# A change to a kernel

A Trainium2 kernel in raw Bass. Each change is traced through the code before it is run; then its result is given, and at the end why.

## The inputs

The reference program's inputs, by name, type and shape:

~~~text
x: float32 [8, 128, 128]
cond_512: float32 [8, 64]
L0_cond_W_dec: float32 [64, 3870]
L0_cond_b_dec: float32 [3870]
L0_cond_V: float32 [30, 128]
L0_ffn_q_w: float32 [128, 128]
L0_ffn_q_b: float32 [128]
L0_ffn_k_w: float32 [128, 64]
L0_ffn_k_b: float32 [64]
L0_ffn_v_w: float32 [128, 64]
L0_ffn_v_b: float32 [64]
L0_ffn_o_w: float32 [128, 128]
L0_ffn_o_b: float32 [128]
L0_ffn_router_w: float32 [128, 8]
L0_ffn_router_b: float32 [8]
L0_ffn_w1: float32 [8, 128, 256]
L0_ffn_b1: float32 [8, 256]
L0_ffn_w2: float32 [8, 256, 128]
L0_ffn_b2: float32 [8, 128]
L1_cond_k_aff_w: float32 [128, 64]
L1_cond_k_aff_b: float32 [128]
L1_cond_k_w: float32 [128, 128]
L1_cond_k_b: float32 [128]
L1_cond_o_aff_w: float32 [128, 64]
L1_cond_o_aff_b: float32 [128]
L1_cond_o_w: float32 [128, 128]
L1_cond_o_b: float32 [128]
L1_ffn_router_w: float32 [8, 128]
L1_ffn_w1: float32 [8, 128, 512]
L1_ffn_w2: float32 [8, 512, 128]
~~~

## The kernel

This version passes the check below. Parts that the changes do not touch are left out, as marked.

~~~python
from contextlib import ExitStack
import concourse.bass as bass
from concourse import mybir
BATCH, SEQ, D = 8, 128, 128
TOK = BATCH * SEQ
HALF = 512
HALVES = TOK // HALF
PER_HALF = HALF // SEQ
COND = 64
RANK = 30
HEADS, KPH = 16, 4
GROUPS = HEADS // 4
E = 8
CHUNKS = (256 // 128, 512 // 128)
H1, D1 = 16, D // 16
NEAR = H1 // 2 + 1
MOE_SCALE = 0.3
DEMOD_EPS = 1e-8
TOP_EPS = 1e-8
F32 = mybir.dt.float32
FR = mybir.dt.float32r
F16 = mybir.dt.float16
ALU = mybir.AluOpType
ACT = mybir.ActivationFunctionType
AX = mybir.AxisListType
def columns(*fields):
    at, found = 0, {}
    for name, width in fields:
        found[name] = (at, at + width)
        at += width
    return found, at
ROWS = 32
COND_AT, COND_W = columns(("cond", ROWS), ("ubias", 128), ("kaff", D), ("oaff", D), ("wdec", ROWS * D))
QKV = 3 * HEADS * KPH
PROJ_AT, PROJ_W = columns(("vt", 128), ("w", QKV), ("bias", QKV), ("one", 1), ("mq", 1), ("mk", 1), ("vrep", 128), ("ident", 128), ("spread", 128))
CONST_AT, CONST_W = columns(
    ("ident", 128), ("wk", D), ("wk_t", D), ("wo_t", D), ("kb", D), ("ow", D), ("rw0", E), ("rw1", E),
    ("rb", BATCH * E), ("rank", BATCH * E), ("b1", E * CHUNKS[0]), ("ob0", 1), ("ob1", 1))
JOBS = [(layer, e, half) for layer in range(2) for e in range(E) for half in range(HALVES)]
CHUNK_LIST = [(j, fc) for j, (layer, _, _) in enumerate(JOBS) for fc in range(CHUNKS[layer])]
FIRST_CHUNK = {j: c for c, (j, fc) in enumerate(CHUNK_LIST) if fc == 0}
# ... lines 42 to 50 stand in the diff
LAG = 2
def program(nc, cond_pack, proj_pack, x_t, const_pack, sel_pack, w_layer0, w_layer1, out):
    with ExitStack() as ctx:
        def sb(name, shape, dt=F32):
            return ctx.enter_context(nc.sbuf_tensor(name, shape, dt))
        def sem(name):
            return ctx.enter_context(nc.semaphore(name))
        bank = [ctx.enter_context(nc.psum_tensor(f"bank{i}", [128, 512], F32)) for i in range(8)]
        early = sb("early", [128, COND_W])
        condp = early[0:COND + 1, :]
        ao = early[:, 0:TOK]
        projp = sb("projp", [128, PROJ_W])
        g = sb("g", [128, 3, 512])
        cbs = sb("cbs", [128, 2, 512])
        xT = sb("xT", [128, TOK])
        const = sb("const", [128, CONST_W])
        selp = sb("selp", [16, E * 128 + 128])
        raw = sb("raw", [128, 2, 1024])
        def C(name):
            a, b = CONST_AT[name]
            return const[:, a:b]
        def PP(name):
            a, b = PROJ_AT[name]
            return projp[:, a:b]
        def CP(name):
# ... lines 76 to 80 left out
        sel = sb("sel", [16, E * 128], FR)
        probs = sb("probs", [128, 2, 4, 512])
        urows = probs[:, 0, 0:2, :].rearrange("p a b -> p (a b)")
        urep = sb("urep", [128, BATCH, 4, ROWS])
# ... lines 85 to 95 left out
        av = sb("av", [128, 2, SEQ])
        rz = sb("rz", [128, SEQ])
        newton = sb("newton", [128, SEQ])
        xhs = sb("xhs", [128, TOK])
        mo = sb("mo", [128, TOK])
        mo_hi = sb("mo_hi", [128, TOK], FR)
        mo_lo = sb("mo_lo", [128, TOK], FR)
        w_hi = sb("w_hi", [128, 3 * 1024], FR)
        w_lo = sb("w_lo", [128, 3 * 1024], FR)
        g_hi = sb("g_hi", [128, 3, 512], FR)
        g_lo = sb("g_lo", [128, 3, 512], FR)
        weighted = sb("weighted", [128, 2, 512])
        acc = xT
        x1 = sb("x1", [128, TOK])
        rt = sb("rt", [128, 8, BATCH, E])
        rs = sb("rs", [128, 8, BATCH, 1])
        parts = sb("parts", [128, BATCH, 2 * E], FR)
        comb_t = sb("comb_t", [16, HALVES, HALF], FR)
        style = sb("style", [128, 2, BATCH])
        style2 = sb("style2", [128, 2, BATCH])
        wsq = sb("wsq", [128, 2, D])
        demod_step = sb("demod_step", [128, 2 * BATCH])
        demod = sb("demod", [128, 2, BATCH])
        wmod = sb("wmod", [128, BATCH, D])
        kx2 = val[:, 0:4, :].rearrange("p a b -> p (a b)").rearrange("p (b c) -> p b c", b=BATCH)
        gram = val[:, 4:6, :].rearrange("p t (s h) -> p t s h", s=H1)
# ... lines 122 to 128 stand in the diff
            a = t[:, ...] if not isinstance(t, bass.AP) else t
            return bass.AP(tensor=a.tensor, offset=a.offset + first, ap=[list(a.ap[0]), *[list(x) for x in dims]])
        def u_copy(blk, n):
            return (urep[:, :, blk, :].rearrange("p b (c k) -> p b c k", c=4)[:, :, :, 4 * n:4 * n + 4],
                    view(bank[4 + n], 0, [[1, BATCH], [32, 4], [128, 4]]))
        ld_proj, ld_cond, ld_x, ld_const = sem("ld_proj"), sem("ld_cond"), sem("ld_x"), sem("ld_const")
        ld_w = [sem("ld_w_even"), sem("ld_w_odd")]
        stored = sem("stored")
        zeros_made, consts_made, sel_done = sem("zeros_made"), sem("consts_made"), sem("sel_done")
        wstack_mm, wstack_done = sem("wstack_mm"), sem("wstack_done")
        u_mm, u_rows, u_tr, u_done, u_copied = sem("u_mm"), sem("u_rows"), sem("u_tr"), sem("u_done"), sem("u_copied")
        style_mm, ubias_done, style_done = sem("style_mm"), sem("ubias_done"), sem("style_done")
        demod_mm, demod_log, demod_read, demod_done, diag_done = (
            sem("demod_mm"), sem("demod_log"), sem("demod_read"), sem("demod_done"), sem("diag_done"))
        wmod_mm, wmod_done, wsq_done = sem("wmod_mm"), sem("wmod_done"), sem("wsq_done")
        val_zero, val_clear, av_read, sums_mm = sem("val_zero"), sem("val_clear"), sem("av_read"), sem("sums_mm")
        t_mm, t_hi, t_done = sem("t_mm"), sem("t_hi"), sem("t_done")
        proj_mm, k_hi, k_done, v_done, hs_done = sem("proj_mm"), sem("k_hi"), sem("k_done"), sem("v_done"), sem("hs_done")
        q_mm, q_hi, s1_mm, mx_done = sem("q_mm"), sem("q_hi"), sem("s1_mm"), sem("mx_done")
        negm_mm, q_done, s2_mm, exp_done = sem("negm_mm"), sem("q_done"), sem("s2_mm"), sem("exp_done")
# ... lines 149 to 156 stand in the diff
            sem("cb_mm"), sem("cb_read"), sem("weighted_done"), sem("acc_done"), sem("x1_done"))
        kx_dup, far_sum = sem("kx_dup"), sem("far_sum")
        kx_mm, kx_done, sub_done, soft_exp, a_done, prod_near, prod_far = (
            sem("kx_mm"), sem("kx_done"), sem("sub_done"), sem("soft_exp"), sem("a_done"), sem("prod_near"), sem("prod_far"))
        att_mm, att_read = sem("att_mm"), sem("att_read")
        dve_chain, pool_chain = sem("dve_chain"), sem("pool_chain")
        block = ctx.enter_context(nc.Block())
        def weight_slot(k):
            return 512 * (k % 6) if k < E else 1024 * ((k - E + 1) % 3)
        def slot_free(k):
            if k < E:
                return k - 6 if k >= 6 else None
            return {0: 3, 1: 5, 2: 7}.get(k - E, k - 3)
        UNITS = [(kind, half, i) for half in range(HALVES)
                 for kind, n in (("k", GROUPS), ("v", half), ("hs", 1)) for i in range(n)]
        PROJ_BANKS = [3, 4, 5, 6, 7]
        def unit_free(u):
            kind = UNITS[u][0]
            n = sum(1 for x in UNITS[:u + 1] if x[0] == kind)
            return {"k": k_done, "v": v_done, "hs": hs_done}[kind], n
        @block.sync
        def _(sp):
            sp.dma_start(condp, cond_pack[:]).then_inc(ld_cond, 16)
            sp.dma_start(projp[:], proj_pack[:]).then_inc(ld_proj, 16)
            sp.dma_start(xT[:], x_t[:]).then_inc(ld_x, 16)
# ... lines 182 to 190 left out
            for half in range(HALVES):
                sp.wait_ge(acc_done, 2 * JOBS_PER_LAYER - HALVES + half + 1)
                sp.dma_start(out[:, half * HALF:(half + 1) * HALF],
                             x1[:, half * HALF:(half + 1) * HALF]).then_inc(stored, 16)
            sp.wait_ge(stored, 16 * HALVES)
        @block.tensor
        def _(pe):
            def mm(dst, lhs, rhs, start=True, stop=True, **kw):
                return nc.tensor.matmul(dst, lhs, rhs, start=start, stop=stop, **kw)
            def keep_warm(n, free_bank):
                for _ in range(n):
                    mm(free_bank[:], zeros[:, 0:128], zeros[:])
            pe.wait_ge(zeros_made, 1)
            keep_warm(WARM_UP, bank[7])
            pe.wait_ge(ld_cond, 16)
            a = COND_AT["wdec"][0]
            for n in range(2):
                for c in range(4):
                    m = mm(bank[1 + n][32 * c:32 * c + 32, :], CP("cond"),
# ... lines 210 to 212 left out
            mm(bank[0][:, 0:8], CP("ubias"), cond)
            mm(bank[0][:, 8:16], CP("kaff"), cond)
            mm(bank[0][:, 16:24], CP("oaff"), cond).then_inc(style_mm, 1)
            pe.wait_ge(ld_proj, 16)
            mm(bank[3][:, 0:QKV], PP("vt"), PP("w")).then_inc(wstack_mm, 1)
# ... lines 218 to 224 left out
            for b in range(BATCH):
                m = mm(bank[1 + b // PER_HALF][:, SEQ * (b % PER_HALF):SEQ * (b % PER_HALF + 1)],
                       urep[:, b, :, :].rearrange("p a b -> p (a b)"), xT[:, SEQ * b:SEQ * (b + 1)])
                if b % PER_HALF == PER_HALF - 1:
                    m.then_inc(t_mm, 1)
            pe.wait_ge(wstack_done, 1)
            for u, (kind, half, i) in enumerate(UNITS):
# ... lines 232 to 237 left out
                if kind == "k":
                    m = mm(dst[:], wst[:, 1, 128 * i:128 * (i + 1)], ts[:, tokens])
                elif kind == "v":
                    for b in range(BATCH):
                        m = mm(dst[:, 64 * b:64 * (b + 1)], ts[:, SEQ * b:SEQ * (b + 1)], wc[:, 128:192])
                else:
                    m = mm(dst[:], vst[:], ts[:, tokens])
# ... lines 245 to 247 left out
            for w in range(2):
                m = mm(bank[0][:, 32 + 8 * w:40 + 8 * w], wsq[:, w, :], style2[:, w, :])
            m.then_inc(demod_mm, 1)
            def queries(b):
                if b >= 2:
                    pe.wait_ge(q_done, b - 1)
                for G in range(GROUPS):
                    m = mm(bank[1 + b % 2][:, 128 * G:128 * (G + 1)], wst[:, 0, 128 * G:128 * (G + 1)],
                           ts[:, SEQ * b:SEQ * (b + 1)], start=G == 0, stop=False, skip_group_check=True)
                m.then_inc(q_mm, 1)
            def first_scores(b, r):
# ... lines 259 to 261 left out
                for G in range(GROUPS):
                    m = mm(bank[3 + r][:, 128 * G:128 * (G + 1)], hi16[rows, b % 2, 128 * G:128 * (G + 1)],
                           kop[rows, G, SEQ * b:SEQ * (b + 1)], tile_position=(32 * r, 0))
# ... lines 265 to 271 left out
            def minus_max(b):
                pe.wait_ge(mx_done, 4 * (b + 1))
                for G in range(GROUPS):
                    m = mm(bank[1 + b % 2][:, 128 * G:128 * (G + 1)], negm[:, b % 2, G, :], ident16[:],
                           start=False, stop=G == GROUPS - 1, skip_group_check=True)
                m.then_inc(negm_mm, 1)
            def sums(b, G):
                cols = slice(128 * G, 128 * (G + 1))
                for r in range(4):
                    h = 4 * G + r
                    m = mm(bank[7][32 * r:32 * r + 32, 0:SEQ], val[:, b, 32 * h:32 * h + 32],
# ... lines 283 to 286 left out
            def spread_sums(b):
# ... lines 288 to 290 left out
                mm(bank[0][:, 0:SEQ], PP("spread"), av[:, b % 2, :]).then_inc(sums_mm, 1)
            def output_projection(b):
                pe.wait_ge(ao_done, b + 1)
                pe.wait_ge(ld_const, 32)
                mm(bank[7][:, 0:SEQ], C("ow"), ao[:, SEQ * b:SEQ * (b + 1)]).then_inc(mo_mm, 1)
            def logits(layer, t):
                pe.wait_ge(mo_done, layer * BATCH + t + 1)
                m = mm(bank[LOGIT_BANK[layer]][:, E * t:E * (t + 1)], mo[:, SEQ * t:SEQ * (t + 1)], C(f"rw{layer}"))
# ... lines 299 to 301 left out
            for b in range(BATCH):
# ... lines 303 to 305 left out
                for r in range(4):
                    rows = slice(32 * r, 32 * r + 32)
                    for G in range(GROUPS):
                        m = mm(bank[3 + r][:, 128 * G:128 * (G + 1)], kop[rows, G, SEQ * b:SEQ * (b + 1)],
                               qop[rows, b % 2, 128 * G:128 * (G + 1)], tile_position=(32 * r, 0))
                    m.then_inc(s2_mm, 1)
                if b == 1:
                    pe.wait_ge(demod_done, 1)
                if b >= 1:
                    spread_sums(b - 1)
                if b >= 2:
                    output_projection(b - 2)
                if b + 1 < BATCH:
                    pe.wait_ge(q_hi, b + 2)
                    for r in range(4):
                        first_scores(b + 1, r)
                if b == 0:
                    pe.wait_ge(v_done, 1)
                if b >= 2:
                    pe.wait_ge(mo_done, b - 1)
                pe.wait_ge(exp_done, 4 * (b + 1))
                for G in range(GROUPS):
                    sums(b, G)
                    if b + 1 < BATCH and G == MAX_AFTER:
                        minus_max(b + 1)
            for t in range(BATCH - 2):
                logits(0, t)
            spread_sums(BATCH - 1)
            output_projection(BATCH - 2)
            logits(0, BATCH - 2)
# ... lines 336 to 355 stand in the diff
            def first_product(c):
                j, fc = CHUNK_LIST[c]
# ... lines 358 to 366 stand in the diff
                tokens = slice(half * HALF, (half + 1) * HALF)
                at = slots(k, fc, 1)
                dst = bank[1 + c % 3][:]
                mm(dst, w_hi[:, at], mo_hi[:, tokens], stop=False)
                mm(dst, w_hi[:, at], mo_lo[:, tokens], start=False, stop=False)
                mm(dst, w_lo[:, at], mo_hi[:, tokens], start=False).then_inc(h_mm, 1)
            def second_product(c):
                j, fc = CHUNK_LIST[c]
# ... lines 375 to 380 stand in the diff
                at = slots(k, n + fc, 1)
                dst = bank[(4, 7)[j % 2]][:]
                mm(dst, w_hi[:, at], g_hi[:, c % 3, :], start=fc == 0, stop=False)
                mm(dst, w_hi[:, at], g_lo[:, c % 3, :], start=False, stop=False)
# ... lines 385 to 411 stand in the diff
                m.then_inc(kx_mm, 1)
            def output(b):
                pe.wait_ge(att_read, b + 1)
                if b >= 2:
                    pe.wait_ge(mo_done, BATCH + b - 1)
                mm(bank[5 + b % 2][:, 0:SEQ], C("wo_t"), att_t[:, b % 2, :]).then_inc(mo_mm, 1)
            for b in range(BATCH):
                if b >= 2:
                    pe.wait_ge(att_read, b - 1)
                pe.wait_ge(far_sum, b + 1)
                for s in FAR_LEFT + NEAR_SLOTS:
                    if s == NEAR_SLOTS[0]:
                        pe.wait_ge(prod_near, b + 1)
                    m = mm(bank[3 + b % 2][:, 0:128], prod[:, b % 2, 128 * s:128 * (s + 1)], C("ident"),
                           start=s == FAR_LEFT[0], stop=s == NEAR_SLOTS[-1])
                m.then_inc(att_mm, 1)
                if b >= 1:
                    output(b - 1)
                if b >= 2:
                    logits(1, b - 2)
# ... lines 432 to 438 stand in the diff
            def activate(dst, src, func, **kw):
                return nc.scalar.activation(dst, src, func, **kw)
            nc.scalar.preload_act_table_set("natural_log_exp_and_others")
            act.wait_ge(u_mm, 2)
            activate(urows[:, 512:1024], bank[2][:], ACT.Copy).then_inc(u_rows, 1)
            act.wait_ge(u_tr, 8)
            for blk in range(4):
                ins = activate(*u_copy(blk, 1), ACT.Copy)
            ins.then_inc(u_copied, 1)
            act.wait_ge(ubias_done, 1)
            for b in range(BATCH):
                if b % PER_HALF == 0:
                    act.wait_ge(t_mm, b // PER_HALF + 1)
                activate(ts[:, SEQ * b:SEQ * (b + 1)],
                         bank[1 + b // PER_HALF][:, SEQ * (b % PER_HALF):SEQ * (b % PER_HALF + 1)],
                         ACT.Identity, bias=ubias[:, b:b + 1]).then_inc(t_hi, 1)
            nk = 0
            for u, (kind, half, i) in enumerate(UNITS):
                src = bank[PROJ_BANKS[u % len(PROJ_BANKS)]][:]
                if kind == "hs":
                    continue
                act.wait_ge(proj_mm, u + 1)
                if kind == "k":
                    if nk >= 2:
                        act.wait_ge(k_done, nk - 1)
                    activate(hi16[:, nk % 2, :], src, ACT.Copy).then_inc(k_hi, 1)
                    nk += 1
                else:
                    act.wait_ge(val_clear, 1)
                    for G in range(GROUPS):
                        ins = activate(view(val[:], (128 + KPH) * G, [[512, BATCH], [32, 4], [1, KPH]]),
                                       view(src, 4 * KPH * G, [[HEADS * KPH, BATCH], [KPH, 4], [1, KPH]]), ACT.Copy)
                    ins.then_inc(v_done, 1)
            def query_parts(b):
                act.wait_ge(q_mm, b + 1)
                if b < 2:
                    act.wait_ge(k_done, GROUPS * HALVES)
                else:
                    act.wait_ge(q_done, b - 1)
                activate(hi16[:, b % 2, :], bank[1 + b % 2][:], ACT.Copy).then_inc(q_hi, 1)
            def first_output(b):
                act.wait_ge(mo_mm, b + 1)
                activate(mo[:, SEQ * b:SEQ * (b + 1)], bank[7][:, 0:SEQ], ACT.Identity, bias=C("ob0")).then_inc(mo_done, 1)
            def read_values(b):
# ... lines 483 to 485 left out
                activate(av[:, b % 2, :], bank[7][:, 0:SEQ], ACT.Copy).then_inc(av_read, 1)
            def inverse_sums(b):
# ... lines 488 to 490 left out
                activate(rz[:], bank[0][:, 0:SEQ], ACT.Ln).then_inc(log_done, 1)
                act.wait_ge(log_done, b + 1)
                activate(rz[:], rz[:], ACT.Exp, scale=-1.0).then_inc(inv_done, 1)
# ... lines 494 to 496 left out
            activate(flat, bank[0][:, 32:48], ACT.Ln, bias=eps[:]).then_inc(demod_log, 1)
            act.wait_ge(demod_log, 1)
            activate(flat, flat, ACT.Exp, scale=-0.5).then_inc(demod_read, 1)
            for b in range(BATCH):
                if b + 1 < BATCH:
                    query_parts(b + 1)
                if b >= 1:
                    read_values(b - 1)
                for r in range(4):
                    act.wait_ge(s2_mm, 4 * b + r + 1)
                    if b >= 2 and r == 0:
                        act.wait_ge(av_mm, b - 1)
                    activate(probs[:, b % 2, r, :], bank[3 + r][:], ACT.Exp,
                             scale=float(KPH) ** -0.5).then_inc(exp_done, 1)
                if b >= 2:
                    first_output(b - 2)
                if b >= 1:
                    inverse_sums(b - 1)
            read_values(BATCH - 1)
            inverse_sums(BATCH - 1)
            first_output(BATCH - 2)
            def soft(q):
                act.wait_ge(sub_done, q + 1)
                pair = amat[:, q % 2, :, :, :].rearrange("p t s h -> p (t s h)")
                activate(pair, pair, ACT.Exp, scale=float(D1) ** -0.5).then_inc(soft_exp, 1)
            def block_output(b):
                act.wait_ge(mo_mm, BATCH + b + 1)
                activate(mo[:, SEQ * b:SEQ * (b + 1)], bank[5 + b % 2][:, 0:SEQ],
                         ACT.Identity, scale=demod[:, 1, b:b + 1], bias=C("ob1")).then_inc(mo_done, 1)
# ... lines 526 to 534 stand in the diff
                    _, e, half = JOBS[j]
                    act.wait_ge(h_mm, c + 1)
                    if c >= 3:
                        act.wait_ge(lo_done, c - 2)
                    a = CONST_AT["b1"][0] + CHUNKS[0] * e + fc
                    bias = dict(bias=const[:, a:a + 1]) if layer == 0 else {}
                    activate(g[:, c % 3, :], bank[1 + c % 3][:], ACT.Gelu, **bias).then_inc(gelu_done, 1)
# ... lines 542 to 560 stand in the diff
                rows = kx2[:, half * PER_HALF:(half + 1) * PER_HALF, :]
                activate(rows[:, :, 128:256], rows[:, :, 0:128], ACT.Copy).then_inc(kx_dup, 1)
                if half == 0:
                    soft(0)
            for b in range(BATCH):
                if b % 2 == 0 and b + 2 < BATCH:
                    soft(b // 2 + 1)
                act.wait_ge(att_mm, b + 1)
                if b >= 2:
                    act.wait_ge(mo_mm, BATCH + b - 1)
                activate(att_t[:, b % 2, :], bank[3 + b % 2][:, 0:128], ACT.Copy,
                         scale=style[:, 1, b:b + 1]).then_inc(att_read, 1)
                if b >= 1:
# ... lines 574 to 581 stand in the diff
            v = nc.vector
            linked = [0]
            def link(ins):
                ins.then_inc(dve_chain, 1)
                linked[0] += 1
                dve.wait_ge(dve_chain, linked[0])
            v.memset(zeros[:], 0.0).then_inc(zeros_made, 1)
            v.memset(negm[:], 0.0)
            v.memset(eps[:], DEMOD_EPS)
            link(v.memset(wst[:].bitcast(F32), 0.0))
            dve.wait_ge(u_mm, 1)
            v.tensor_copy(urows[:, 0:512], bank[1][:]).then_inc(u_rows, 1)
            dve.wait_ge(ld_proj, 16)
            dve.wait_ge(wstack_mm, 1)
            link(v.tensor_tensor(wfull[:], bank[3][:, 0:QKV], PP("bias"), ALU.add))
            v.tensor_copy(ident16[:], PP("ident")).then_inc(consts_made, 1)
            dve.wait_ge(u_tr, 8)
            for blk in range(4):
                ins = v.tensor_copy(*u_copy(blk, 0))
            ins.then_inc(u_done, 1)
            dve.wait_ge(style_mm, 1)
            v.tensor_copy(ubias[:], bank[0][:, 0:8]).then_inc(ubias_done, 1)
            link(v.tensor_copy(style[:].rearrange("p w b -> p (w b)"), bank[0][:, 8:24]))
            v.tensor_tensor(style2[:], style[:], style[:], ALU.mult).then_inc(style_done, 1)
            v.tensor_copy(wc[:], wfull[:])
            link(v.tensor_copy(vst[:], PP("vrep")))
            for rows in (slice(32, 64), slice(96, 128)):
                v.tensor_tensor(vst[rows, :], PP("vrep")[rows, :], vst[rows, :].bitcast(F32), ALU.subtract)
                ins = v.tensor_tensor(wc[rows, :], wfull[rows, :], wc[rows, :].bitcast(F32), ALU.subtract)
            link(ins)
# ... lines 612 to 615 left out
            for b in range(BATCH):
                dve.wait_ge(t_hi, PER_HALF * (b // PER_HALF + 1))
                cols = slice(SEQ * b, SEQ * (b + 1))
                ins = v.scalar_tensor_tensor(
                    ts[64:128, cols], bank[1 + b // PER_HALF][64:128, SEQ * (b % PER_HALF):SEQ * (b % PER_HALF + 1)],
                    ubias[64:128, b:b + 1], ts[64:128, cols].bitcast(F32), ALU.add, ALU.subtract)
                if b % PER_HALF == PER_HALF - 1:
                    ins.then_inc(t_done, 1)
            nk = 0
            for u, (kind, half, i) in enumerate(UNITS):
                src = bank[PROJ_BANKS[u % len(PROJ_BANKS)]][:]
                tokens = slice(half * HALF, (half + 1) * HALF)
                if kind == "k":
                    nk += 1
                    dve.wait_ge(k_hi, nk)
                    v.scalar_tensor_tensor(kop[:, i, tokens], hi16[:, (nk - 1) % 2, :], PP("mk"), src,
                                           ALU.mult, ALU.add).then_inc(k_done, 1)
                elif kind == "hs":
                    dve.wait_ge(proj_mm, u + 1)
                    v.tensor_tensor(xhs[:, tokens], src, xT[:, tokens], ALU.add).then_inc(hs_done, 1)
            def normalise(b):
                dve.wait_ge(inv_done, b + 1)
                link(v.tensor_tensor(newton[:], bank[0][:, 0:SEQ], rz[:], ALU.mult))
                link(v.scalar_tensor_tensor(newton[:], newton[:], 2.0, rz[:], ALU.subtract, ALU.mult))
                v.scalar_tensor_tensor(ao[:, SEQ * b:SEQ * (b + 1)], av[:, b % 2, :], -1.0, newton[:],
                                       ALU.mult, ALU.mult).then_inc(ao_done, 1)
            def split_output(layer, half):
                tokens = slice(half * HALF, (half + 1) * HALF)
                dve.wait_ge(mo_done, layer * BATCH + PER_HALF * (half + 1))
                link(v.tensor_copy(mo_hi[:, tokens], mo[:, tokens]))
                v.tensor_tensor(mo_lo[:, tokens], mo[:, tokens], mo_hi[:, tokens].bitcast(F32),
                                ALU.subtract).then_inc(mo_split, 1)
            def demodulation():
                flat = demod[:].rearrange("p w b -> p (w b)")
                dve.wait_ge(demod_read, 1)
                link(v.tensor_tensor(demod_step[:], flat, flat, ALU.mult))
                link(v.scalar_tensor_tensor(demod_step[:], bank[0][:, 32:48], DEMOD_EPS, demod_step[:], ALU.add, ALU.mult))
                link(v.tensor_scalar(demod_step[:], demod_step[:], -0.5, 1.5, ALU.mult, ALU.add))
                v.tensor_tensor(flat, flat, demod_step[:], ALU.mult).then_inc(demod_done, 1)
                dve.wait_ge(demod_done, 1)
                for b in range(BATCH):
                    ins = v.tensor_scalar(diag[:, b, :], PP("ident"), demod[:, 0, b:b + 1], None, ALU.mult)
                ins.then_inc(diag_done, 1)
            for b in range(BATCH):
                for r in range(4):
                    dve.wait_ge(s1_mm, 4 * b + r + 1)
                    if b >= 2 and r == 0:
                        dve.wait_ge(negm_mm, b - 1)
                    v.tensor_reduce(negm[:, b % 2, :, 32 * r + 16:32 * r + 17],
                                    bank[3 + r][:].rearrange("p (g t) -> p g t", g=GROUPS),
                                    AX.X, ALU.max, negate=True).then_inc(mx_done, 1)
                dve.wait_ge(negm_mm, b + 1)
                dve.wait_ge(q_hi, b + 1)
                v.scalar_tensor_tensor(qop[:, b % 2, :], hi16[:, b % 2, :], PP("mq"), bank[1 + b % 2][:],
# ... lines 670 to 682 stand in the diff
                top, inv, most, second, total = (rs[:, i, :, :] for i in (0, 1, 2, 3, 4))
                src = bank[LOGIT_BANK[layer]][:, 0:BATCH * E].rearrange("p (t e) -> p t e", t=BATCH)
                rank = C("rank").rearrange("p (t e) -> p t e", t=BATCH)
                def pick(dst, values, largest):
                    link(v.tensor_tensor(key, values, largest.to_broadcast(wide), ALU.is_equal))
                    link(v.tensor_tensor(key, key, rank, ALU.mult))
                    link(v.tensor_reduce(most, key, AX.X, ALU.max))
                    link(v.tensor_tensor(dst, key, most.to_broadcast(wide), ALU.is_equal))
                dve.wait_ge(rt_mm, layer + 1)
                if layer == 0:
                    link(v.tensor_tensor(logits, src, C("rb").rearrange("p (t e) -> p t e", t=BATCH), ALU.add))
                else:
                    link(v.tensor_copy(logits, src))
                link(v.tensor_reduce(top, logits, AX.X, ALU.max))
# ... lines 697 to 720 stand in the diff
                if j >= 2:
# ... lines 722 to 746 stand in the diff
                tokens = slice(half * HALF, (half + 1) * HALF)
                dve.wait_ge(acc_done, JOBS_PER_LAYER - HALVES + half + 1)
                v.scalar_tensor_tensor(x1[:, tokens], acc[:, tokens], MOE_SCALE, xhs[:, tokens],
                                       ALU.mult, ALU.add).then_inc(x1_done, 1)
            def keys(half):
                dve.wait_ge(kx_mm, half + 1)
                v.tensor_tensor(kx2[:, half * PER_HALF:(half + 1) * PER_HALF, 0:128],
                                bank[1 + half][:].rearrange("p (t c) -> p t c", t=PER_HALF),
                                view(C("kb"), 0, [[0, PER_HALF], [1, 128]]), ALU.add).then_inc(kx_done, 1)
            def mark(ins):
                ins.then_inc(dve_chain, 1)
                linked[0] += 1
                return linked[0]
            def head_products(q):
                pair = kx2[:, 2 * q:2 * q + 2, :]
                dve.wait_ge(kx_dup, q // 2 + 1)
                return mark(v.tensor_tensor(dots.rearrange("p (t s c) -> p t s c", t=2, s=NEAR),
                                            view(pair, 0, [[256, 2], [0, NEAR], [1, 128]]),
                                            view(pair, 0, [[256, 2], [D1, NEAR], [1, 128]]), ALU.mult))
            def near_scores(q, done):
                dve.wait_ge(dve_chain, done)
                return mark(v.tensor_reduce(gram[:, :, 0:NEAR, 0:H1],
                                            dots.rearrange("p (t s h d) -> p t s h d", t=2, s=NEAR, h=H1), AX.X, ALU.add))
            def double_heads(q, done):
# ... lines 771 to 776 left out
            def maxima(q, done):
                dve.wait_ge(dve_chain, done)
                return mark(v.tensor_reduce(small[:, q % 2, 0, :, :], gram[:, :, :, 0:H1].rearrange("p t s h -> p t h s"),
                                            AX.X, ALU.max))
            def less_maximum(q, done):
# ... lines 782 to 784 left out
                v.tensor_tensor(amat[:, q % 2, :, :, :], gram[:, :, :, 0:H1],
                                view(small[:, q % 2, 0, :, :], 0, [[H1, 2], [0, H1], [1, H1]]),
                                ALU.subtract).then_inc(sub_done, 1)
            def exponentials_sum(q):
                dve.wait_ge(soft_exp, q + 1)
                return mark(v.tensor_reduce(small[:, q % 2, 1, :, :], amat[:, q % 2, :, :, :].rearrange("p t s h -> p t h s"),
                                            AX.X, ALU.add))
# ... lines 792 to 831 left out
            split_output(1, 0)
# ... lines 833 to 835 left out
        def _(pool):
# ... lines 837 to 840 left out
            def split_weights(k):
# ... lines 842 to 845 left out
                if slot_free(k) is not None:
                    pool.wait_ge(y_mm, END_CHUNK[slot_free(k) * HALVES + HALVES - 1])
# ... lines 848 to 850 left out
                p.tensor_tensor(w_lo[:, at], raw[:, k % 2, 0:width], w_hi[:, at].bitcast(F32),
                                ALU.subtract).then_inc(w_done, 1)
            def accumulate(j):
                layer, _, half = JOBS[j]
                total = acc if layer == 0 else x1
                tokens = slice(half * HALF, (half + 1) * HALF)
                pool.wait_ge(weighted_done, j + 1)
                if j >= 1:
                    pool.wait_ge(acc_done, j)
                p.tensor_tensor(total[:, tokens], total[:, tokens], weighted[:, j % 2, :], ALU.add).then_inc(acc_done, 1)
            def layer_of_experts(layer):
                for e in range(E):
# ... lines 863 to 867 left out
                    for half in range(HALVES):
                        accumulate(k * HALVES + half)
            for k in range(6):
                split_weights(k)
                if k == 0:
                    pool.wait_ge(ld_const, 32)
                    for w, name in enumerate(("wk_t", "wo_t")):
                        p.tensor_tensor(wsq[:, w, :], C(name), C(name), ALU.mult).then_inc(wsq_done, 1)
            pool.wait_ge(acc_init, HALVES)
            layer_of_experts(0)
            split_weights(E + 1)
            for b in range(BATCH):
# ... lines 880 to 888 left out
                first, second = (prod[:, i, 128 * n:128 * (n + 3)] for n in (NEAR, NEAR + 3))
                p.tensor_tensor(first, first, second, ALU.add).then_inc(far_sum, 1)
            pool.wait_ge(kx_mm, HALVES)
            layer_of_experts(1)
def kernel(**inputs):
# ... lines 894 to 942 left out
    sel = np.zeros((2, E, E, 128), f32)
    for e in range(E):
        sel[:, e, e] = 1.0
    sel_pack = np.concatenate([sel.reshape(16, E * 128), np.tile(t["L0_ffn_b2"], (2, 1))], 1)
# ... lines 947 to 964 left out
    return np.ascontiguousarray(r.results[0]["out_t"].T).reshape(BATCH, SEQ, D)
~~~

## The check

Each version is built for the chip and then run in the instruction-level simulator with its race detector on. The run must end, and the outputs must be finite and agree with the reference within bounds. A version can fail by a data race, a semaphore race, a deadlock, NaN or inf, wrong values, a read of memory that it has not written, or a refusal by the build. The simulator fills memory that was never written with NaN and refuses most reads of bytes that still belong to an earlier tile. The race detector takes semaphore waits and drains, with what follows from them, as order. Queue order serves between TensorE's matmuls and transposes, except in the row-tile case below; on another engine it does not order a compute instruction's write after an earlier compute instruction's read, whatever the distance. It also counts as data races, when nothing orders them, two engines on one PSUM bank and 32-partition quadrant, reads included; two matmuls from different row tiles of one tiling mode into one bank and quadrant; and two Pool instructions in which different Q7 cores both read or both write the same 16 partitions, the cores being counted from each operand's start partition. A wait on an engine's compute instruction covers its earlier compute instructions. Most reads of SBUF or PSUM bytes last written under another tensor's name are refused, padding included.

## Change 1, to the kernel above

~~~diff
--- before.py
+++ after.py
@@ -42,9 +42,10 @@
 END_CHUNK = {j: c + 1 for c, (j, fc) in enumerate(CHUNK_LIST)}
 JOBS_PER_LAYER = E * HALVES
 WARM_UP = 14
-B2_AFTER = (4, 6)
-ROUTING_FILL = 12
-LOGIT_BANK = (3, 7)
+B2_AFTER = (5, 6)
+LOGIT_BANK = (6, 7)
+ROUTE_AFTER = (5, 7)
+WMOD_AFTER = (20, 24)
 MAX_AFTER = 1
 NEAR_SLOTS = list(range(NEAR))
 FAR_LEFT = list(range(NEAR, NEAR + 3)) + list(range(NEAR + 6, H1))
@@ -122,7 +123,7 @@
         amat = val[:, 6:8, :].rearrange("p i (t s h) -> p i t s h", t=2, s=H1)
         dots = early[:, 0:2 * NEAR * D]
         att_t = early[:, 2 * NEAR * D:2 * NEAR * D + 2 * SEQ].rearrange("p (i c) -> p i c", i=2)
-        diag = g[:, 0:2, :].rearrange("p a b -> p (a b)").rearrange("p (b c) -> p b c", b=BATCH)
+        diag = urep[:].rearrange("p b a r -> p b (a r)")
         prod = probs[:, :, :, :].rearrange("p i a b -> p i (a b)")
         small = sb("small", [128, 2, 2, 2, H1])
         def view(t, first, dims):
@@ -149,8 +150,8 @@
         av_mm, log_done, inv_done, ao_done = sem("av_mm"), sem("log_done"), sem("inv_done"), sem("ao_done")
         mo_mm, mo_done, mo_split = sem("mo_mm"), sem("mo_done"), sem("mo_split")
         rt_mm, rt_sub, rt_exp, parts_done = sem("rt_mm"), sem("rt_sub"), sem("rt_exp"), sem("parts_done")
-        parts_tr, comb_done, comb_two, b2_mm, acc_init = (
-            sem("parts_tr"), sem("comb_done"), sem("comb_two"), sem("b2_mm"), sem("acc_init"))
+        parts_tr, comb_done, b2_mm, acc_init = (
+            sem("parts_tr"), sem("comb_done"), sem("b2_mm"), sem("acc_init"))
         w_done, h_mm, gelu_done, hi_done, lo_done, y_mm = (
             sem("w_done"), sem("h_mm"), sem("gelu_done"), sem("hi_done"), sem("lo_done"), sem("y_mm"))
         cb_mm, cb_read, weighted_done, acc_done, x1_done = (
@@ -336,20 +337,26 @@
             output_projection(BATCH - 1)
             logits(0, BATCH - 1)
             def route(layer):
-                if layer == 0:
-                    pe.wait_ge(diag_done, 1)
-                    for b in range(BATCH):
-                        m = mm(bank[5 + b // PER_HALF][:, SEQ * (b % PER_HALF):SEQ * (b % PER_HALF + 1)],
-                               C("wk"), diag[:, b, :])
-                    m.then_inc(wmod_mm, 1)
-                pe.wait_ge(rt_exp, layer + 1)
-                keep_warm(ROUTING_FILL, bank[4])
                 pe.wait_ge(parts_done, layer + 1)
                 for half in range(HALVES):
                     for t in range(PER_HALF):
-                        m = nc.tensor.transpose(bank[(0, 7)[half]][0:16, 128 * t:128 * (t + 1)],
+                        m = nc.tensor.transpose(bank[(0, 6)[half]][0:16, 128 * t:128 * (t + 1)],
                                                 parts[:, half * PER_HALF + t, :].bitcast(F32), C("ident"))
                     m.then_inc(parts_tr, 1)
+            def broadcast(j):
+                _, e, half = JOBS[j]
+                if j >= 2:
+                    pe.wait_ge(cb_read, j - 1)
+                mm(bank[5 + j % 2][:], sel[:, 128 * e:128 * (e + 1)], comb_t[:, half, :]).then_inc(cb_mm, 1)
+            def modulated_keys(half):
+                if half == 0:
+                    pe.wait_ge(diag_done, 1)
+                    pe.wait_ge(acc_init, HALVES)
+                else:
+                    pe.wait_ge(wmod_done, half)
+                for b in range(half * PER_HALF, (half + 1) * PER_HALF):
+                    m = mm(bank[0][:, SEQ * (b % PER_HALF):SEQ * (b % PER_HALF + 1)], C("wk"), diag[:, b, :])
+                m.then_inc(wmod_mm, 1)
             def slots(k, first, count):
                 base = weight_slot(k) + 128 * first
                 return slice(base, base + 128 * count)
@@ -358,9 +365,8 @@
                 layer, e, half = JOBS[j]
                 k = layer * E + e
                 if fc == 0:
-                    if j >= 2:
-                        pe.wait_ge(cb_read, j - 1)
-                    mm(bank[5 + j % 2][:], sel[:, 128 * e:128 * (e + 1)], comb_t[:, half, :]).then_inc(cb_mm, 1)
+                    if e == 0:
+                        pe.wait_ge(mo_split, layer * HALVES + half + 1)
                     pe.wait_ge(w_done, k + 1)
                 if c >= 3:
                     pe.wait_ge(hi_done, c - 2)
@@ -375,6 +381,8 @@
                 layer, e, half = JOBS[j]
                 k = layer * E + e
                 n = CHUNKS[layer]
+                if fc == 0 and e > 0:
+                    broadcast(j)
                 if fc == 0 and j >= 2:
                     pe.wait_ge(weighted_done, j - 1)
                 pe.wait_ge(lo_done, c + 1)
@@ -385,27 +393,29 @@
                 mm(dst, w_lo[:, at], g_hi[:, c % 3, :], start=False, stop=fc == n - 1).then_inc(y_mm, 1)
             def experts(layer):
                 first, end = FIRST_CHUNK[layer * JOBS_PER_LAYER], END_CHUNK[(layer + 1) * JOBS_PER_LAYER - 1]
-                pe.wait_ge(mo_split, HALVES * (layer + 1))
-                pe.wait_ge(comb_done, layer + 1)
-                pe.wait_ge(comb_two, layer + 1)
-                pe.wait_ge(wmod_done, 1)
-                pe.wait_ge(sel_done, 1)
                 for c in range(first, end + LAG):
                     if c < end:
                         first_product(c)
                     if c - LAG >= first:
                         second_product(c - LAG)
+                    if c == first + ROUTE_AFTER[layer]:
+                        route(layer)
+                        pe.wait_ge(sel_done, 1)
+                        pe.wait_ge(comb_done, HALVES * (layer + 1))
+                        broadcast(layer * JOBS_PER_LAYER)
+                        broadcast(layer * JOBS_PER_LAYER + 1)
+                    if layer == 0 and c in WMOD_AFTER:
+                        modulated_keys(WMOD_AFTER.index(c))
                     if layer == 0 and c in B2_AFTER:
                         half = B2_AFTER.index(c)
                         if half == 1:
                             pe.wait_ge(acc_init, 1)
                         mm(bank[0][:], selp[:, E * 128:], comb_t[:, half, :].bitcast(F32)).then_inc(b2_mm, 1)
-            route(0)
             experts(0)
             for half in range(HALVES):
                 pe.wait_ge(x1_done, half + 1)
                 if half == 0:
-                    pe.wait_ge(wmod_done, 1)
+                    pe.wait_ge(wmod_done, HALVES)
                 for b in range(half * PER_HALF, (half + 1) * PER_HALF):
                     m = mm(bank[1 + half][:, SEQ * (b % PER_HALF):SEQ * (b % PER_HALF + 1)],
                            x1[:, SEQ * b:SEQ * (b + 1)], wmod[:, b, :])
@@ -432,7 +442,6 @@
             output(BATCH - 1)
             logits(1, BATCH - 2)
             logits(1, BATCH - 1)
-            route(1)
             experts(1)
         @block.scalar
         def _(act):
@@ -526,9 +535,6 @@
             def routing(layer):
                 act.wait_ge(rt_sub, layer + 1)
                 activate(rt[:, 1, :, :], rt[:, 0, :, :], ACT.Exp).then_inc(rt_exp, 1)
-            def second_weights(layer):
-                act.wait_ge(parts_tr, HALVES * (layer + 1))
-                activate(comb_t[:, 1, :], bank[7][0:16, :], ACT.Copy).then_inc(comb_two, 1)
             def experts(layer):
                 for c in range(FIRST_CHUNK[layer * JOBS_PER_LAYER], END_CHUNK[(layer + 1) * JOBS_PER_LAYER - 1]):
                     j, fc = CHUNK_LIST[c]
@@ -542,19 +548,19 @@
                     if c >= 3:
                         act.wait_ge(y_mm, c - 2)
                     activate(g_hi[:, c % 3, :], bank[1 + c % 3][:], ACT.Gelu, **bias).then_inc(hi_done, 1)
+                    if layer == 0 and c in WMOD_AFTER:
+                        half = WMOD_AFTER.index(c)
+                        act.wait_ge(wmod_mm, half + 1)
+                        for b in range(half * PER_HALF, (half + 1) * PER_HALF):
+                            ins = activate(wmod[:, b, :], bank[0][:, SEQ * (b % PER_HALF):SEQ * (b % PER_HALF + 1)],
+                                           ACT.Copy, scale=style[:, 0, b:b + 1])
+                        ins.then_inc(wmod_done, 1)
                     if layer == 0 and c in B2_AFTER:
                         half = B2_AFTER.index(c)
                         act.wait_ge(b2_mm, half + 1)
                         activate(acc[:, half * HALF:(half + 1) * HALF], bank[0][:], ACT.Copy).then_inc(acc_init, 1)
             first_output(BATCH - 1)
             routing(0)
-            act.wait_ge(wmod_mm, 1)
-            for b in range(BATCH):
-                ins = activate(wmod[:, b, :], bank[5 + b // PER_HALF][:, SEQ * (b % PER_HALF):SEQ * (b % PER_HALF + 1)],
-                               ACT.Copy, scale=style[:, 0, b:b + 1])
-            ins.then_inc(wmod_done, 1)
-            nc.scalar.preload_act_table_set("gelu_and_others")
-            second_weights(0)
             experts(0)
             for half in range(HALVES):
                 act.wait_ge(kx_done, half + 1)
@@ -574,8 +580,6 @@
                     block_output(b - 1)
             block_output(BATCH - 1)
             routing(1)
-            nc.scalar.preload_act_table_set("gelu_and_others")
-            second_weights(1)
             experts(1)
         @block.vector
         def _(dve):
@@ -670,13 +674,14 @@
                                        ALU.mult, ALU.add).then_inc(q_done, 1)
                 if b == 0:
                     demodulation()
+                if b == BATCH - 2:
+                    split_output(0, 0)
                 if b >= 2:
                     normalise(b - 2)
             dve.wait_ge(ld_const, 32)
             v.tensor_copy(sel[:], selp[:, 0:E * 128]).then_inc(sel_done, 1)
             normalise(BATCH - 2)
             normalise(BATCH - 1)
-            split_output(0, 0)
             def routing(layer):
                 wide = [128, BATCH, E]
                 logits, p, one, key, two, rest = (rt[:, i, :, :] for i in (2, 1, 3, 4, 5, 6))
@@ -697,24 +702,35 @@
                 v.tensor_tensor(rt[:, 0, :, :], logits, top.to_broadcast(wide), ALU.subtract).then_inc(rt_sub, 1)
                 split_output(layer, 1)
                 dve.wait_ge(rt_exp, layer + 1)
-                link(v.tensor_reduce(total, p, AX.X, ALU.add))
+                first = FIRST_CHUNK[layer * JOBS_PER_LAYER]
+                v.tensor_reduce(total, p, AX.X, ALU.add)
                 link(v.tensor_reduce(top, p, AX.X, ALU.max))
                 pick(one, p, top)
+                lower_part(first)
                 link(v.scalar_tensor_tensor(rest, one, -2.0, p, ALU.mult, ALU.add))
                 link(v.tensor_reduce(second, rest, AX.X, ALU.max))
+                lower_part(first + 1)
                 pick(two, rest, second)
+                lower_part(first + 2)
                 link(v.tensor_tensor(one, one, two, ALU.add))
                 v.tensor_tensor(one, one, p, ALU.mult)
                 link(v.tensor_tensor(inv, top, second, ALU.add))
                 if layer == 0:
                     link(v.scalar_tensor_tensor(inv, total, TOP_EPS, inv, ALU.mult, ALU.add))
                 link(v.reciprocal(inv, inv))
+                lower_part(first + 3)
                 link(v.tensor_tensor(one, one, inv.to_broadcast(wide), ALU.mult))
                 link(v.tensor_copy(parts[:, :, 0:E], one))
                 v.tensor_tensor(parts[:, :, E:2 * E], one, parts[:, :, 0:E].bitcast(F32),
                                 ALU.subtract).then_inc(parts_done, 1)
-                dve.wait_ge(parts_tr, layer * HALVES + 1)
-                v.tensor_copy(comb_t[:, 0, :], bank[0][0:16, :]).then_inc(comb_done, 1)
+                for c in range(first + 4, first + ROUTE_AFTER[layer]):
+                    lower_part(c)
+                for half in range(HALVES):
+                    dve.wait_ge(parts_tr, layer * HALVES + half + 1)
+                    v.tensor_copy(comb_t[:, half, :], bank[(0, 6)[half]][0:16, :]).then_inc(comb_done, 1)
+                broadcast_read(layer * JOBS_PER_LAYER)
+                broadcast_read(layer * JOBS_PER_LAYER + 1)
+                weigh(layer * JOBS_PER_LAYER)
             def weigh(j):
                 dve.wait_ge(y_mm, END_CHUNK[j])
                 dve.wait_ge(cb_read, j + 1)
@@ -722,25 +738,29 @@
                     dve.wait_ge(acc_done, j - 1)
                 v.tensor_tensor(weighted[:, j % 2, :], bank[(4, 7)[j % 2]][:], cbs[:, j % 2, :],
                                 ALU.mult).then_inc(weighted_done, 1)
+            def lower_part(c):
+                dve.wait_ge(gelu_done, c + 1)
+                dve.wait_ge(hi_done, c + 1)
+                if c >= 3:
+                    dve.wait_ge(y_mm, c - 2)
+                v.tensor_tensor(g_lo[:, c % 3, :], g[:, c % 3, :], g_hi[:, c % 3, :].bitcast(F32),
+                                ALU.subtract).then_inc(lo_done, 1)
+            def broadcast_read(j):
+                dve.wait_ge(cb_mm, j + 1)
+                if j >= 2:
+                    dve.wait_ge(weighted_done, j - 1)
+                v.tensor_copy(cbs[:, j % 2, :], bank[5 + j % 2][:]).then_inc(cb_read, 1)
             def experts(layer):
-                first, end = FIRST_CHUNK[layer * JOBS_PER_LAYER], END_CHUNK[(layer + 1) * JOBS_PER_LAYER - 1]
-                for c in range(first, end + LAG):
+                first_job = layer * JOBS_PER_LAYER
+                first, end = FIRST_CHUNK[first_job], END_CHUNK[first_job + JOBS_PER_LAYER - 1]
+                for c in range(first + ROUTE_AFTER[layer], end + LAG):
                     if c < end:
-                        dve.wait_ge(gelu_done, c + 1)
-                        dve.wait_ge(hi_done, c + 1)
-                        if c >= 3:
-                            dve.wait_ge(y_mm, c - 2)
-                        v.tensor_tensor(g_lo[:, c % 3, :], g[:, c % 3, :], g_hi[:, c % 3, :].bitcast(F32),
-                                        ALU.subtract).then_inc(lo_done, 1)
-                        j, fc = CHUNK_LIST[c]
-                        if fc == 0:
-                            dve.wait_ge(cb_mm, j + 1)
-                            if j >= 2:
-                                dve.wait_ge(weighted_done, j - 1)
-                            v.tensor_copy(cbs[:, j % 2, :], bank[5 + j % 2][:]).then_inc(cb_read, 1)
-                    d = c - LAG
-                    if first <= d and END_CHUNK[CHUNK_LIST[d][0]] == d + 1:
-                        weigh(CHUNK_LIST[d][0])
+                        lower_part(c)
+                    j, fc = CHUNK_LIST[c - LAG]
+                    if fc == 0 and j >= first_job + HALVES:
+                        broadcast_read(j)
+                    if END_CHUNK[j] == c - LAG + 1 and j > first_job:
+                        weigh(j)
             routing(0)
             experts(0)
             for half in range(HALVES):
~~~

### Trace

1. Inventory of the diff.
 - Constants: `B2_AFTER` becomes (5,6), `LOGIT_BANK` (6,7); `ROUTE_AFTER` (5,7) and `WMOD_AFTER` (20,24) are new, `ROUTING_FILL` goes.
 - `diag` moves from `g` to `urep`. `comb_two` goes.
 - PE: `route` loses the modulated keys, the `rt_exp` wait and the filler; its second half goes to bank 6. `broadcast` and `modulated_keys` (bank 0) are new. `first_product` waits `mo_split` for e=0; `second_product` broadcasts for e>0. `experts` loses five entry waits.
 - ACT: wmod copies move into `experts`; `second_weights` and two table preloads go.
 - DVE: `split_output(0,0)` moves to b=6; `routing` interleaves `lower_part`, reads both transposed halves and does the first broadcasts; `experts` starts late.

2. Numbers. Layer 0 has jobs 0..15 and chunks 0..31 (two each); layer 1 has jobs 16..31 and chunks 32..95 (four each). Products use banks 1..3, sums 4 and 7, broadcasts 5 and 6, and b2 and wmod bank 0.

3. `diag` in `urep`. The [128,8,4,32] tile flattens to [128,8,128] F32, the shape of the writes. Can DVE overwrite `urep` while PE still reads it for `t_mm`? DVE passed `dve.wait_ge(t_hi, PER_HALF * (b // PER_HALF + 1))`, reaching 8; ACT's fifth `t_hi` follows `act.wait_ge(t_mm, 2)`. That chain covers the reads and the earlier copies. The bytes keep the same tensor's name. The old home, `g`, is now written by chunk 0's Gelu, before wmod, and nothing printed still needs it for `diag`.

4. `split_output(0,0)` at DVE b=6 waits `mo_done` 4. Is that circular? DVE has already passed `negm_mm` 7, posted by PE at its b=5 after `pe.wait_ge(mo_done, b - 1)`, i.e. 4. The value is therefore present already. Its `link`s keep `mo_hi` before `mo_lo`, and no earlier instruction reads either.

5. Logits in bank 6. The last reader of scores there is ACT's exp; PE passed `exp_done` 32 before `sums`, ahead of `logits(0, t)`. DVE reads the logits after `rt_mm`. The next write to bank 6 is the half-1 transpose, after `parts_done`, which is later in DVE's chain than `link(v.tensor_tensor(logits, src, ...))`. `broadcast(1)` then follows `comb_done` 2.

6. Layer 0 entry banks without the old waits. Chunk 0 writes bank 1, chunk 1 bank 2, chunk 2 bank 3. Query banks 1 and 2 were last read for `qop`, which the second scores consume; their wait is in left-out lines. Independently, `mo_done` 8 before `logits(0,7)` depends through ACT and DVE's `normalise(7)` on everything DVE did in the loop. Bank 7 for job 1 was last read by `first_output(7)`, covered by the same `mo_done` 8.

7. First trips, layer 0. PE c=0,1: products only. c=2: `second_product(0)` needs `lo_done` 1; DVE supplies it after `pick(one, p, top)`. c=3, 4 and 5 need `lo_done` 2, 3 and 4, all posted before `parts_done`. `lower_part(3)` needs `y_mm` 1 and `hi_done` 4; ACT chunk 3 needs `lo_done` 1 and `y_mm` 1. PE at c=5 then takes `parts_done`. Meanwhile DVE does `lower_part(4)`: `hi_done` 5 comes from ACT chunk 4 (`lo_done` 2, `y_mm` 2). Transposes run, DVE posts `comb_done` 2, and PE broadcasts jobs 0 and 1. No cycle.

8. b2. At c=5 PE writes bank 0 after `comb_done` 2, so DVE has left it. ACT after chunk 5 waits `b2_mm` 1. At c=6 PE's `broadcast(2)` needs `cb_read` 1 and the product `weighted_done` 1: DVE's routing tail gives both, as `weigh(0)` needs only `y_mm` 2 and `cb_read` 1. Then `acc_init` 1, b2 half 1, `acc_init` 2, which starts Pool's `accumulate(0)`. DVE first needs `acc_done` 1 in `weigh(2)` at c=7, past this point.

9. DVE loop coverage. Starting at c=5, c-2=3 is job 1's last chunk, so `weigh(1)` runs; c=6 reaches chunk 4 and `broadcast_read(2)`; c=33 weighs job 15. In layer 1 the start is c=39, chunk 37; job 17 ends at chunk 39 and is weighed at c=41; job 18 begins at chunk 40. Job 16 is weighed in `routing`. Nothing is skipped or doubled.

10. Layer 1 routing against bank 7: chunk 36 (job 17) writes bank 7, which held the logits, before `route`. Could it overwrite them early? `second_product(36)` waits `lo_done` 37, and `lower_part(36)` is among `first + 4 ...` after `parts_done`, so the logits are long read. At c=39 PE needs `lo_done` 38, and DVE runs through `lower_part(38)` before its `parts_tr` wait. ACT chunk 38 needs `y_mm` 36, posted at c=37. The order advances.

11. wmod. At c=20 PE has `acc_init` 2, so bank 0 is free. ACT copies after chunk 20 and posts `wmod_done` 1; PE needs that only at c=24. The later keys wait for `HALVES`. `style` reaches ACT through `diag_done` and `wmod_mm`.

12. Buffers. `g_lo` reuse is held by `y_mm` c-2, `g` by `lo_done` c-2, `cbs` by `weighted_done` j-1, broadcast banks by `cb_read` j-1. `comb_t` in layer 1 is rewritten after `parts_tr` 3, whose transposes follow all old broadcasts in PE order; the Trainium skill says matmuls complete in program order. `total` loses its link, but the link on the following `top` reduction covers it; its reader is many links later. WAR on `top` passes through `rt_exp`.

13. Removed preloads: does Gelu meet a wrong table? The Trainium skill states that a compiler pass places a load before every activation that needs one. `soft` already returned to Exp after Gelu without any preload.

14. Operands: `comb_t` half 1 is now a DVE fp32 PSUM read into FR in SBUF, the form half 0 already had. `sel_done` is waited before the first broadcast.

15. Weighing: no fault is found. The riskiest new access is chunk 36's write to bank 7 over the layer 1 logits, closed by `pe.wait_ge(lo_done, c + 1)`. The unseen lines leave some doubt; the forecast is a pass.

Verdict before the run: it passes the check (chance of passing: 86 in 100).

### Result

The version passed the check.

## Why change 1 passed

A near version deadlocked:

~~~text
DeadlockException: Deadlock detected!
simulate(): machine quiescent with 6 timeline(s) still parked — deadlock:
  Core 0: PL waits for ACT, ACT waits for PE, PE waits for DVE, DVE waits for PL.
  Core 0: PL is stuck at I-3714 (EventSemaphore, just before kernel.py:880): acc_init (Sem162) is 1 and must be >= 2. ACT I-2151 (Activation, kernel.py:449) would add 1, but comes 3 instructions after I-2146, where ACT is stuck.
  Core 0: ACT is stuck at I-2146 (EventSemaphore, just before kernel.py:449): h_mm (Sem164) is 11 and must be >= 12. PE I-875 (Matmult, kernel.py:200) would add 1, but comes 6 instructions after I-868, where PE is stuck; 84 more instructions would add to it.
[cut]
~~~

From that version to this one:

~~~diff
--- before.py
+++ after.py
@@ -43,5 +43,5 @@
 JOBS_PER_LAYER = E * HALVES
 WARM_UP = 14
-B2_AFTER = (8, 11)
+B2_AFTER = (5, 6)
 LOGIT_BANK = (6, 7)
 ROUTE_AFTER = (5, 7)
~~~

The tight spot is the start of the accumulators. Pool's `pool.wait_ge(acc_init, HALVES)` needs both b2 copies before `accumulate(0)` can post `acc_done` 1, and DVE needs that at c=7, in `weigh(2)`. `B2_AFTER = (5, 6)` keeps it right: PE issues b2 half 1 at c=6, when `broadcast(2)` needs only `cb_read` 1 and `second_product(4)` only `weighted_done` 1 and `lo_done` 5, all given in DVE's `routing`. ACT then posts `acc_init` 2 after chunk 6, which needs no further `weigh`.

With `(8, 11)`, the message shows `acc_init` at 1: the first copy, after chunk 8, was made and the second, after chunk 11, was not. By the code, DVE likely parks in `weigh(2)` on `acc_done` 1, with `weighted_done` 2 and `lo_done` 8. At c=10 PE issues `first_product(10)`, making `h_mm` 11 as printed, then likely stops in `second_product(8)`, which wants `weighted_done` 3. ACT wants `h_mm` 12 for chunk 11, so Pool never sees `acc_init` 2. That is the printed ring PL, ACT, PE, DVE; the exact PE and DVE waits are cut from the message.

The deciding rule comes from the code: the second b2 copy may not depend on a chunk that itself needs the first accumulation.

The trace in hindsight. Step 8 decided it: it placed `acc_init` 2 at c=6 and the first need for `acc_done` 1 "in `weigh(2)` at c=7, past this point". The near run confirms that this order matters. Step 6 met left-out lines for the `qop` readers but closed the banks separately through `mo_done` 8. The pass settles, in the simulator, the doubt that step 15 left about unseen lines; the chip was not run. Step 15 named chunk 36's write to bank 7 as riskiest, while the near run points at the b2 timing that step 8 had closed.

To carry over. When an initialising step is moved inside a pipelined loop, list the consumer that waits for all of its parts and check that the last part is issued before any iteration that needs that consumer's first result.
